# A change to a kernel

A Trainium2 kernel in raw Bass. Each change is traced through the code before it is run; then its result is given, and at the end why.

## The inputs

The reference program's inputs, by name, type and shape:

~~~text
x: float32 [64, 64, 256]
cond_64: float32 [64, 64]
fside_16xSxS_0: float32 [16, 64, 64]
mask_BxS_bf1: bool [64, 64]
mask_BxS_bk0: bool [64, 64]
L0_cond_g_norm: float32 [256]
L0_cond_Wq: float32 [256, 1024]
L0_cond_Wkv: float32 [256, 128]
L0_cond_q_scale: float32 [64]
L0_cond_k_scale: float32 [64]
L0_cond_null_attn_bias: float32 [16]
L0_cond_w0: float32 [1, 256]
L0_cond_b0: float32 [256]
L0_cond_g0: float32 [256]
L0_cond_w1: float32 [256, 256]
L0_cond_b1: float32 [256]
L0_cond_g1: float32 [256]
L0_cond_w2: float32 [256, 16]
L0_cond_b2: float32 [16]
L0_cond_Wout: float32 [1024, 256]
L0_cond_g_out: float32 [256]
L0_ffn_W_fc: float32 [1024, 256]
L0_ffn_W_proj: float32 [256, 1024]
L1_cond_g_in: float32 [256]
L1_cond_null_attn_bias: float32 [16]
L1_cond_Wq: float32 [256, 1024]
L1_cond_Wkv: float32 [256, 128]
L1_cond_Wo: float32 [1024, 256]
L1_cond_g_out: float32 [256]
L1_ffn_g1: float32 [256]
L1_ffn_g2: float32 [256]
L1_ffn_Wq: float32 [256, 256]
L1_ffn_Wkc: float32 [64, 256]
L1_ffn_Wvc: float32 [64, 256]
L1_ffn_Wo: float32 [256, 256]
L1_ffn_Wr: float32 [8, 256]
L1_ffn_expert_bias: float32 [8]
L1_ffn_sW1: float32 [256, 256]
L1_ffn_sW2: float32 [256, 256]
L1_ffn_sW3: float32 [256, 256]
L1_ffn_eW1: float32 [8, 256, 256]
L1_ffn_eW2: float32 [8, 256, 256]
L1_ffn_eW3: float32 [8, 256, 256]
~~~

## The kernel

This version passes the check below. Parts that the changes do not touch are left out, as marked.

~~~python
from contextlib import ExitStack
import concourse.bass as bass
import numpy as np
from concourse import mybir
F32 = mybir.dt.float32
F32R = mybir.dt.float32r
BF16 = mybir.dt.bfloat16
U8 = mybir.dt.uint8
I32 = mybir.dt.int32
ALU = mybir.AluOpType
ACT = mybir.ActivationFunctionType
AX = mybir.AxisListType
P = 128
SEQS, S, D = 64, 64, 256
TILES = SEQS * S // P
# ... lines 16 to 19 left out
KVN = 2 * DH + H
FF = 4 * D
FC = FF // P
G4 = 4
GROUPS = TILES // G4
GT = G4 * P
VP, VV = 4, 4
FIRST_LOADS, LAST_LOADS = 16 * 2, 16 * 5
V_USES = 64 * 2 * TILES // VV
LATE = 4
XFULL = 3
TURNED = 3
G2 = 2
QT = G2 * P
QBANKS = CH // 2
PAIRS = TILES // G2
HB = 4
CB = HB * DH // P
QKV = D + 2 * DH
E = 8
EP = E + 1
TOP_K = 2
ROUTED = TOP_K * TILES + E
SHARED_SLOT = 1
FIRST = TILES
# ... lines 45 to 52 stand in the diff
ROW = D + 8
REGION = SEQS * S + P
UNUSED = E * REGION
EW = 3 * KD * D
REL = dict(ln=1, act=2, Tp=3, T=4, mm=5, out=6)
WHOLE = 1.5 * 2.0 ** 23
ORDER = (SHARED_SLOT, 2, 3, 4, 0, 8, 5, 6, 7)
NEG = -1e30
LIF_STEPS, LIF_BETA, LIF_THRESHOLD = 5, 0.9, 1.0
FIRES = LIF_STEPS
def columns(*widths):
    at = 0
    for n in widths:
        yield at, n
        at += n
SMALL = KD + 2 * DH + 1 + H + 2 + 2 * DH
R_SMALL = 5 * D + KD * D + KD * H + 1
def spikes(y):
    one, mem, n = np.float32(1.0), np.float32(0.0), 0
    for _ in range(LIF_STEPS):
        reset = one if mem > np.float32(LIF_THRESHOLD) else np.float32(0.0)
        mem = np.float32(LIF_BETA) * mem + y - reset * np.float32(LIF_THRESHOLD)
        n += int(mem > np.float32(LIF_THRESHOLD))
    return n
def least_with(n):
    low, high = np.float32(0.0).view(np.int32), np.float32(2.0).view(np.int32)
    while high - low > 1:
        mid = (low + high) // 2
        low, high = (low, mid) if spikes(np.int32(mid).view(np.float32)) >= n else (mid, high)
    return float(np.int32(high).view(np.float32))
LEVELS = [least_with(n + 1) for n in range(LIF_STEPS)]
BLK = 2 * TILES
# ... lines 85 to 97 left out
def pipeline(eng, body, begun, ahead, behind, between=None):
    first, last = behind + 1, TILES - ahead
    first += first % 2
    last -= last % 2
    for i in range(begun, first):
        body(i, i % 2)
        if between:
            between(i)
    with eng.Fori(first // 2, last // 2) as pair:
        body(2 * pair, 0)
        body(2 * pair + 1, 1)
    for i in range(last, TILES + behind):
        body(i, i % 2)
        if between:
            between(i)
SPLIT_STEP = [-4, -3, -2, 0, 1, 2, 3, 4, 5] + list(range(10, 28))
def expert_steps(eng, step, first_half=None):
# ... lines 115 to 119 left out
    with eng.Fori((FIRST + 2 * BUFS) // BUFS, end // BUFS) as turn:
        for m in range(BUFS):
            step(BUFS * turn + m, m, "routed")
# ... lines 123 to 134 left out
def build(nc, a, out):
    ctx = ExitStack()
    with ctx:
# ... lines 138 to 168 left out
        def sem(name):
            if name not in sems:
                sems[name] = ctx.enter_context(nc.semaphore(name))
            return sems[name]
# ... lines 173 to 178 left out
        psT = ctx.enter_context(nc.psum_tensor("psT", [P, 2, 512], F32))
        psW = ctx.enter_context(nc.psum_tensor("psW", [P, 512], F32))
        psM = ctx.enter_context(nc.psum_tensor("psM", [P, 512], F32))
# ... lines 182 to 227 left out
        xfull = [sb("attw", "xfull0", [P, KD, P], F32), sb("end", "xfull1", [P, KD, P], F32),
                 [sb(where, f"xfull2{k}", [P, P], F32) for k, where in enumerate(("attw", "end"))]]
# ... lines 230 to 240 left out
        cT = [[sb(where, f"cT{i}{j}", [P, KD, GT], F32R) for j in range(2)] for i, where in enumerate(("ffn_work", "second_cT"))]
# ... lines 242 to 246 left out
        up_bank = (psW[:], psM[:])
# ... lines 248 to 254 left out
        bwr = sb("blk_w", "bwr", [P, KD, E], F32)
# ... lines 256 to 258 left out
        ebias = sb("const", "ebias", [P, E], F32)
# ... lines 260 to 277 left out
        be = sb("blk_w", "be", [P, HB, S], F32)
# ... lines 279 to 294 left out
        logits = sb("const", "logits", [P, TILES, E], F32)
        iota8 = sb("const", "iota8", [P, E], F32)
        before_f = sb("const", "before_f", [P, P], F32)
        before = sb("const", "before", [P, P], BF16)
        ones = sb("const", "ones", [P, P], BF16)
        top_w = [sb("const", f"top_w{i}", [P, TILES], F32) for i in range(TOP_K)]
# ... lines 301 to 303 left out
        rt = [sb("route2", f"rt{i}", [P, TILES, E], F32) for i in range(4)]
        rc = [sb("route", f"rc{i}", [P, TILES], F32) for i in range(5)]
        chosen = sb("route", "chosen", [P, TILES + 1, E], BF16)
        place_of = sb("route", "place_of", [P, TILES, E], F32)
        iota_rows = sb("route", "iota_rows", [P, TILES], F32)
        iota_tile = sb("route", "iota_tile", [P, ROUTED], F32)
        pos = sb("route", "pos", [P, TOP_K, TILES], F32)
        row_place = sb("route", "row_place", [P, TOP_K, TILES], I32)
        next_row = [sb("route", f"next_row{i}", [P, E], F32) for i in range(3)]
        blank_at = sb("route", "blank_at", [P, E], I32)
        n_tiles = sb("route", "n_tiles", [P, E], F32)
        end_tile = [sb("route", f"end_tile{i}", [P, E], F32) for i in range(2)]
# ... lines 316 to 327 left out
        by_end = nc.alloc_sbuf_tensor_at("by_end", [P, ROUTED, E], F32, offset=place["bias"][0] - 4 * K)
        slot_f = [sb("route", f"slot_f{i}", [P, ROUTED], F32) for i in range(2)]
        both = [nc.alloc_sbuf_tensor_at(f"both{i}", [P, G4, TOP_K, D], F32, offset=w_at + 24 * K + 8 * K * i) for i in range(GROUPS)]
        blank = rows[:, BUFS - 1, :]
        sorted_dram = nc.dram_tensor("sorted", (UNUSED + P, ROW), F32, kind="Internal").ap()
        results = nc.dram_tensor("results", (SEQS * S * TOP_K, D), F32, kind="Internal").ap()
# ... lines 334 to 355 left out
        r_rs = sb("relpos", "r_rs", [P, 2], F32)
        r_out = sb("relpos", "r_out", [H, P], F32)
        wn_tmp = sb("relpos", "wn_tmp", [P, H, DH], F32)
        first_q = nc.alloc_sbuf_tensor_at("first_q", [P, KD, INNER], F32, offset=rp + 24 * K)
        rel_dram = nc.dram_tensor("rel_bias", (H, S, P), F32, kind="Internal").ap()
        x_dram = a["x"].rearrange("(t p) d -> p t d", p=P)
        out_dram = out.rearrange("(t p) d -> p t d", p=P)
        LAYERS = (
            dict(n="a", done=0, cosine=True, mask="mask0", g="g_norm", wq="Wq0", wkv="Wkv0", wo="Wout0", nb="nb0"),
            dict(n="c", done=TILES, cosine=False, mask="mask1", g="g_in", wq="Wq1", wkv="Wkv1", wo="Wo1", nb="nb1"),
        )
        LOADED = {"a": 16, "c": 16 * 12}
        COUNTS = dict(loaded=LOADED["a"], braw=48, causal=2, nk=6 + KD, wn=KD, whi=2 * KD + 1,
                     wlo=KD + 1, mask=1)
        def nth(L, name, n):
            return n + COUNTS[name] if L["done"] else n
        def given_q(L):
            return first_q if L["cosine"] else raw_q
        def x_bank(t):
            return psT[:, t, 0:D] if t < 2 else psM[:, 0:D]
        def read_back(g):
            if g < VV:
                return sem(f"arrived{g}"), V_USES * (2 if g < 2 else 1) + 16
            return sem(f"y_in{g}"), 16
        def xf_bank(i):
# ... lines 381 to 389 stand in the diff
        block = ctx.enter_context(nc.Block())
        @block.sync
        def _(sp):
            def load_layer(L):
                ld = sem("l_loaded")
                if L["cosine"]:
                    sp.dma_start(small[:], a["small"]).then_inc(sem("f_loaded"), 16)
                    sp.dma_start(first_q[:], a[L["wq"]].rearrange("(k p) n -> p k n", p=P)).then_inc(sem("f_loaded"), 16)
                    sp.dma_start(r_small[:], a["r_small"]).then_inc(sem("rel_loaded"), 16)
                    sp.dma_start(wkvn[:, :, 0:2 * DH], a[L["wkv"]].rearrange("(k p) n -> p k n", p=P)).then_inc(ld, 16)
                    sp.dma_start(X[:, 4:TILES, :], x_dram[:, 4:TILES, :]).then_inc(sem("x_in1"), 16)
                    for b in range(2):
                        seq = a[L["mask"]].rearrange("(t b) j -> b t j", b=2)[b:b + 1]
                        for half in range(2):
                            row = half * S + b * (S // 2)
                            sp.dma_start(mask_w[row:row + S // 2, :, :], seq.to_broadcast([S // 2, TILES, S // 4])).then_inc(sem("d_loaded"), 16)
                    sp.dma_start(raw_o[:], a[L["wo"]].rearrange("(k p) n -> p k n", p=P)).then_inc(sem("d_loaded"), 16)
                    return
                sp.dma_start(gcol[:], a[L["g"]].rearrange("(k p) -> p k", p=P), allow_slow_non_contiguous=True).then_inc(ld, 16)
                sp.dma_start(nkb[:], a["null"][0:1, :].to_broadcast([P, DH])).then_inc(ld, 16)
                sp.dma_start(nvb[:], a["null"][1:2, :].to_broadcast([P, DH])).then_inc(ld, 16)
                for half in range(2):
                    sp.dma_start(nvcol[half * DH:(half + 1) * DH, :], a["null"][1:2, :].rearrange("o d -> d o"),
                                 allow_slow_non_contiguous=True).then_inc(ld, 16)
                for b in range(2):
# ... lines 415 to 421 left out
            def load_ffn(t):
# ... lines 423 to 425 left out
                elif t == TILES - 2:
                    sp.wait_ge(sem("t_sp"), TILES - G2)
                    sp.dma_start(raw_fc[:], a["Wfc"].rearrange("(k p) n -> p k n", p=P)).then_inc(sem("f_loaded"), 16)
            def load_block(t):
# ... lines 430 to 436 left out
                sp.dma_start(ebias[:], a["ebias"].rearrange("(o e) -> o e", o=1).to_broadcast([P, E])).then_inc(ld, 16)
# ... lines 438 to 468 left out
            def load_expert(p, slot, done):
                w13 = raw_w[:, slot, 1, 0:2 * KD * D].rearrange("p (k w n) -> p k w n", k=KD, w=2)
                for j, w in enumerate(("W1", "W3")):
# ... lines 472 to 482 left out
                        sp.dma_start(bvv[par][half * DH:(half + 1) * DH, b, :],
                                     v_all[b * S:(b + 1) * S, t, :]).then_inc(sem(f"arrived{par}"), 16)
            for t in range(2):
                spread_block_v(t, t)
            with sp.Fori(1, TILES // 2) as pair:
                spread_block_v(2 * pair, 0)
                spread_block_v(2 * pair + 1, 1)
            sp.wait_ge(sem("t_qp"), 2 * BLK + TILES)
            sp.wait_ge(sem("e_whi"), 3)
            load_expert(2, SHARED_SLOT + 2, sem("e_first"))
            sp.wait_ge(sem("const_pool"), BLANK)
            sp.dma_start(sorted_dram[UNUSED:UNUSED + P, :], blank).then_inc(sem("blanked"), 16)
            sp.wait_ge(sem("d_R"), TILES)
            sp.wait_ge(sem("d_lg"), TILES)
            sp.wait_ge(sem("d_xfa"), TILES)
            for p in (3, EP - 1, EP - 2):
                load_expert(p, (p + 1) % EP, sem("e_rest"))
            for p in range(4, EP - 2):
                load_expert(p, p + 1, sem("e_last"))
            def row_number(table, n, last):
                return nc.values_load_multi_w_load_instructions(
                    table[0:1, n:n + 1], engines=(mybir.EngineType.SP,), min_val=0, max_val=last,
                    skip_runtime_bounds_check_because="it is the first of 128 rows in an expert's region")[1][0]
            sp.wait_ge(sem("r_given"), 4)
            for e in range(E):
# ... lines 508 to 514 stand in the diff
                    sp.wait_ge(sem("e_idx"), r - BUFS + 1)
                at = row_number(tile_row, r, UNUSED)
                sp.dma_start(rows[:, r % BUFS, :], sorted_dram[bass.ds(at, P), :]).then_inc(sem(f"e_rows{r % BUFS}"), 16)
            for m in range(BUFS):
                sp.wait_ge(sem(f"e_stored{m}"), 16 * ROUTED // BUFS)
            for g in range(GROUPS):
                sp.dma_start(both[g][:].rearrange("p j k d -> p (j k d)"),
                             results.rearrange("(p g n) d -> g p (n d)", g=GROUPS, p=P)[g]).then_inc(read_back(g)[0], 16)
            for g in range(GROUPS):
                sp.wait_ge(sem("y_acc"), g + 1)
                sp.dma_start(out_dram[:, G4 * g:G4 * g + G4, :], X[:, G4 * g:G4 * g + G4, :]).then_inc(sem("stored"), 16)
            sp.wait_ge(sem("stored"), 16 * GROUPS)
        @block.gpsimd
        def _(pool):
            c = sem("const_pool")
            nc.gpsimd.memset(ident[:], 0.0).then_inc(c, 1)
            nc.gpsimd.memset(mhalf[:], -0.5).then_inc(c, 1)
            nc.gpsimd.memset(ln_eps[:], 1e-5).then_inc(c, 1)
            nc.gpsimd.memset(rms_eps[:], 1e-6).then_inc(c, 1)
            nc.gpsimd.iota(r_pos[:], pattern=[[0, 1]], base=S - 1, channel_multiplier=-1,
                           allow_small_or_imprecise_dtypes=True).then_inc(c, 1)
            nc.gpsimd.memset(before_f[:], 1.0).then_inc(c, 1)
            nc.gpsimd.memset(ones[:], 1.0).then_inc(c, 1)
            nc.gpsimd.memset(ind[:], 0.0).then_inc(c, 1)
            nc.gpsimd.memset(pick[:], 0.0).then_inc(c, 1)
# ... lines 540 to 652 left out
            def block_step(i, par):
# ... lines 654 to 675 left out
                if live(t):
                    mean_root(1, t, par, ss1, ms1, r1, "d_nx")
                t = i + 3
                if live(t):
                    pool.wait_ge(sem("d_X0"), t + 1)
                    nc.gpsimd.tensor_tensor(O[:, t, :], O[:, t, :], gout1[:], ALU.mult).then_inc(sem("d_X"), 1)
            def block_begins(i):
                if i == TILES + 1:
                    pool.wait_ge(sem("t_sp"), 2 * TILES)
                    nc.gpsimd.memset(blank, 0.0).then_inc(sem("const_pool"), 1)
                    pool.wait_ge(sem("const_pool"), CONSTANTS + 1)
                    nc.gpsimd.memset(blank[:, D:D + 1], float(NOWHERE)).then_inc(sem("const_pool"), 1)
                elif i == TILES + LATE - 2:
                    for n in range(-4, 1):
                        block_step(n, n % 2)
            attention(LAYERS[1], block_begins)
            def numbers(i):
                if i == 6:
                    pool.wait_ge(sem("t_oev"), 2 * TILES)
                    nc.gpsimd.memset(xf_all[:, :, D:ROW], 0.0).then_inc(sem("const_pool"), 1)
                    pool.wait_ge(sem("const_pool"), BLANK + 1)
                    nc.gpsimd.iota(xf_all[:, :, D], pattern=[[TOP_K, TILES]], base=0, channel_multiplier=TOP_K * TILES,
                                   allow_small_or_imprecise_dtypes=True).then_inc(sem("const_pool"), 1)
                elif i == 8:
                    pool.wait_ge(sem("t_bm"), TILES)
# ... lines 701 to 717 stand in the diff
                nc.gpsimd.indirect_dma_start(out=results, out_offset=bass.IndirectOffsetOnAxis(ap=idx[m][:], axis=0),
                                             in_=result[m][:], in_offset=None, bounds_check=SEQS * S * TOP_K - 1,
                                             oob_is_err=False).then_inc(sem(f"e_stored{m}"), 16)
            with pool.Fori(0, ROUTED // BUFS) as turn:
                for m in range(BUFS):
                    store_result(BUFS * turn + m, m)
        @block.scalar
        def _(act):
            def split_hi(L):
                n = L["n"]
                act.wait_ge(sem("l_loaded"), nth(L, "loaded", LOADED[n]))
                act.wait_ge(sem("l_wn"), nth(L, "wn", KD))
                for k in range(KD):
                    nc.scalar.activation(wkvn[:, k, :], wkvn[:, k, :], ACT.Copy, scale=gcol[:, k:k + 1]).then_inc(sem("l_whi"), 1)
            def split_q_hi(L, k):
                nc.scalar.activation(wq[0][:, k, :], given_q(L)[:, k, :], ACT.Copy, scale=gcol[:, k:k + 1]).then_inc(sem("l_whi"), 1)
            def split_out_hi():
                nc.scalar.activation(wout[0][:], raw_o[:], ACT.Copy).then_inc(sem("l_whi"), 1)
            def rel_silu(k):
                act.wait_ge(sem("rel_turn"), 5 * k + REL["ln"])
                nc.scalar.activation(r_h[:], r_h[:], ACT.Silu).then_inc(sem("rel_turn"), 1)
            def rel_transposed(k):
                act.wait_ge(sem("rel_turn"), 5 * k + REL["Tp"])
                nc.scalar.activation(r_hT[:], psW[:, 0:D], ACT.Copy).then_inc(sem("rel_turn"), 1)
            def attention(L, between):
# ... lines 743 to 756 left out
                def probabilities_out(t):
                    if live(t):
                        act.wait_ge(sem("t_pTp"), done + t + 1)
                        reach(act, sem("t_pv"), done + t)
                        nc.scalar.activation(pT[:], psT[:].rearrange("p a (c q) -> p (a c) q", q=P), ACT.Copy).then_inc(sem("t_pT"), 1)
                def output_hi(t):
                    if live(t):
                        reach(act, sem("t_wo"), done + t)
                        act.wait_ge(sem("t_pv"), done + t + 1)
                        for b in range(2):
                            nc.scalar.activation(oT[0][:, :, b * S:b * S + S], psT[:, b, :].rearrange("p (c q) -> p c q", q=S),
# ... lines 768 to 772 left out
                def step(i):
# ... lines 774 to 776 left out
                    if live(t):
                        act.wait_ge(sem("t_kTp"), done + t + 1)
                        reach(act, sem("t_sp"), done + t)
                        nc.scalar.activation(kT[:], psM[:, 0:P], ACT.Copy, scale=ksc[:, 0:1]).then_inc(sem("t_kT"), 1)
                        if L["cosine"] and t % G2 == 0:
                            act.wait_ge(sem("t_ssm"), i + 1)
                            reach(act, sem("t_qmx"), t // G2)
                            for half, bank in enumerate((psM, psW)):
                                ins = nc.scalar.activation(qss[:].rearrange("p j (c a) -> p j c a", a=2)[:, :, :, half],
                                                           bank[:, SS:512].rearrange("p (j c) -> p j c", c=CH), ACT.Copy)
# ... lines 787 to 789 left out
                    if live(t):
                        act.wait_ge(sem("t_kvp"), done + t + 1)
                        reach(act, sem("t_null"), done + t - SN + 1)
                        nc.scalar.activation(sn[t % SN][0:S, :], psM[0:S, 2 * DH:KVN], ACT.Copy)
                        for half in range(2):
                            nc.scalar.activation(sn[t % SN][S:P, :].rearrange("p (c a) -> p c a", a=2)[:, :, half],
                                                 psM[S:P, 2 * DH:KVN].rearrange("p (c a) -> p c a", a=2)[:, :, 1 - half], ACT.Copy)
                        if not L["cosine"]:
                            reach(act, sem("t_kTp"), done + t)
                            nc.scalar.activation(kn[:], psM[:, 0:DH].unsqueeze(1).to_broadcast([P, 2, DH]), ACT.Copy).then_inc(sem("t_kn"), 1)
                        reach(act, sem("t_vp"), done + t)
                        nc.scalar.activation(kvs[:], psM[:, 0:2 * DH], ACT.Copy).then_inc(sem("t_kvs"), 1)
# ... lines 802 to 823 left out
                    if not L["cosine"] and i == TILES + LATE - 2:
                        for n in range(-4, -1):
                            block_step(n, n % 2)
                    elif not L["cosine"] and i == TILES + LATE - 1:
                        block_step(-1, 1)
                        block_step(0, 0)
# ... lines 830 to 854 left out
            def ffn_in_hi(g, par):
                act.wait_ge(sem("f_cTp"), g + 1)
                reach(act, sem("f_up"), FC * (g - 1))
                nc.scalar.activation(cT[par][0][:], psT[:], ACT.Copy).then_inc(sem("f_chi"), 1)
            def second_layer(i):
# ... lines 860 to 865 left out
                elif i == 0:
                    act.wait_ge(sem("d_loaded"), LAST_LOADS)
                    split_out_hi()
                elif i == TILES - 2:
                    act.wait_ge(sem("f_loaded"), FIRST_LOADS + 32)
                    nc.scalar.activation(wpr[0][:], raw_pr[:], ACT.Copy).then_inc(sem("f_whi"), 1)
                elif i == TILES + 1:
# ... lines 873 to 889 left out
            def ffn(g, par, last=False):
                for f in range(FC):
# ... lines 892 to 898 left out
                    elif last and f == 3:
                        split_q_hi(LAYERS[1], 1)
                    elif last and f == 4:
                        split_hi(LAYERS[1])
                    elif last and f == 5:
# ... lines 904 to 920 left out
            def block_step(i, par):
# ... lines 922 to 928 left out
                if live(t):
                    act.wait_ge(sem("t_pv"), BLK + t + 1)
                    reach(act, sem("t_wo"), BLK + t)
                    nc.scalar.activation(boT[0][:], psM[:, 0:D].rearrange("p (k q) -> p k q", q=P), ACT.Copy).then_inc(sem("t_ohi"), 1)
                t = i - 4
                if live(t):
                    act.wait_ge(sem("t_pTp"), BLK + t + 1)
                    reach(act, sem("t_pv"), BLK + t)
                    nc.scalar.activation(bpT[:], psT[:, 1, 0:D].rearrange("p (k q) -> p k q", q=P), ACT.Copy).then_inc(sem("t_pT"), 1)
# ... lines 938 to 943 left out
                if live(t):
                    nc.scalar.activation(xf_all[:, t, 0:D], xf[:], ACT.Copy).then_inc(sem("d_xfa"), 1)
# ... lines 946 to 950 left out
                if live(t):
                    act.wait_ge(sem("t_qTp"), t + 1)
                    reach(act, sem("t_sp"), BLK + t)
                    nc.scalar.activation(bqT[:], psT[:, 0, 0:D].rearrange("p (k q) -> p k q", q=P), ACT.Copy)
                    nc.scalar.activation(bkT[:], psT[:, 0, D:D + P], ACT.Copy, scale=float(DH) ** -0.5).then_inc(sem("t_kT"), 1)
# ... lines 956 to 975 left out
            def split_expert(n, part):
                if (n, part) == (0, 0):
                    act.wait_ge(sem("e_first"), 2 * 48)
                elif (n, part) == (2, 0):
                    act.wait_ge(sem("e_first"), 3 * 48)
                elif (n, part) == (3, 0):
                    act.wait_ge(sem("e_rest"), 3 * 48)
                elif (n, part) == (5, 0):
                    act.wait_ge(sem("e_rest"), 3 * 48)
                elif (n, part) == (6, 0):
# ... lines 986 to 990 left out
            def expert_step(i, m, shared=None):
# ... lines 992 to 998 left out
                if kind(t, shared):
                    act.wait_ge(sem("e_xTp"), t + 1)
                    reach(act, sem("e_up"), t - 1)
                    nc.scalar.activation(exT[par][0][:], psT[:, 1, 0:D].rearrange("p (k q) -> p k q", q=P), ACT.Copy).then_inc(sem("e_xhi"), 1)
                t = i - 4
                if kind(t, shared) == "routed":
                    act.wait_ge(sem("e_dn"), t + 1)
                    n = (m - 4 - FIRST) % BUFS
                    reach(act, sem(f"e_stored{n}"), stored(t - FIRST, n))
                    nc.scalar.activation(result[n][:], psW[:, 0:D], ACT.Copy).then_inc(sem("e_out"), 1)
                t = i - 3
                if kind(t, shared):
                    act.wait_ge(sem("e_hTp"), t + 1)
                    reach(act, sem("e_dn"), t)
                    nc.scalar.activation(ehT[0][:], psT[:, 0, 0:D].rearrange("p (k q) -> p k q", q=P), ACT.Copy).then_inc(sem("e_hhi"), 1)
            def first_half(i):
                if i in BELOW:
                    b = BELOW.index(i)
                    tiles = slice(*BATCHES[b])
                    act.wait_ge(sem("r_exp_in"), b + 1)
                    nc.scalar.activation(rt[0][:, tiles, :], rt[0][:, tiles, :], ACT.Exp).then_inc(sem("r_exp"), 1)
                elif i == ENDS:
                    act.wait_ge(sem("r_exp_in"), 3)
                    nc.scalar.activation(rc[4][:], rc[4][:], ACT.Exp).then_inc(sem("r_exp"), 1)
                for piece in range(3 * EP):
                    if SPLIT_STEP[piece] == i:
                        split_expert(piece // 3, piece % 3)
# ... lines 1026 to 1032 stand in the diff
                act.wait_ge(*read_back(g))
                for k in ((0, 1) if g % 2 else (1,)):
                    for j in range(G4):
                        t = G4 * g + j
                        ins = nc.scalar.activation(both[g][:, j, k, :], both[g][:, j, k, :], ACT.Copy, scale=top_w[k][:, t:t + 1])
                ins.then_inc(sem("y_scaled"), 1)
            expert_steps(act, expert_step, first_half)
            for g in range(GROUPS):
                scale_results(g)
        @block.vector
        def _(dve):
            def null_key(L):
                n = L["n"]
                dve.wait_ge(sem("l_loaded"), nth(L, "loaded", LOADED[n]))
                nk = sem("l_nk")
                if L["cosine"]:
                    nc.vector.tensor_tensor(junk[:], nkb[:], nkb[:], ALU.mult).then_inc(nk, 1)
                    nc.vector.tensor_tensor(qsrow[:], qsrow[:], ksrow[:], ALU.mult).then_inc(nk, 1)
                    nc.vector.tensor_tensor(ksc[:], ksc[:], qsc[:], ALU.mult).then_inc(nk, 1)
                    dve.wait_ge(nk, nth(L, "nk", 3))
                    nc.vector.tensor_reduce(tiny[:, 0:1], junk[:], AX.X, ALU.add).then_inc(nk, 1)
                    nc.vector.tensor_scalar(ksc[:], ksc[:], float(DH) ** 0.5, None, ALU.mult)
                    dve.wait_ge(nk, nth(L, "nk", 4))
                    nc.vector.tensor_scalar(tiny[:, 1:2], tiny[:, 0:1], 1e-24, None, ALU.max).then_inc(sem("nk_turn"), 1)
                    dve.wait_ge(sem("nk_turn"), 2)
                    nc.vector.tensor_scalar(nkb[:], nkb[:], tiny[:, 2:3], float(DH) ** 0.5, ALU.mult, ALU.mult).then_inc(nk, 1)
# ... lines 1059 to 1099 left out
            def attention(L, start, between):
                done = L["done"]
                def output_lo(t):
                    if live(t):
                        reach(dve, sem("t_wo"), done + t)
                        for b in range(2):
                            dve.wait_ge(sem("t_ohi"), 2 * (done + t) + b + 1)
                            nc.vector.scalar_tensor_tensor(oT[1][:, :, b * S:b * S + S], psT[:, b, :].rearrange("p (c q) -> p c q", q=S),
                                                           nvcol[:, 0:1], oT[0][:, :, b * S:b * S + S].bitcast(F32),
                                                           ALU.add, ALU.subtract).then_inc(sem("t_olo"), 1)
# ... lines 1110 to 1258 left out
            def second_layer(i):
                if i == 0:
                    masks(LAYERS[0])
                elif i == 1:
                    split_out_lo(LAYERS[0])
                elif i == TILES - 1:
                    dve.wait_ge(sem("f_whi"), 1)
                    nc.vector.tensor_tensor(wpr[1][:], raw_pr[:], wpr[0][:].bitcast(F32), ALU.subtract).then_inc(sem("f_wlo"), 1)
                elif i == TILES + 1:
# ... lines 1268 to 1271 left out
                elif i == TILES + LATE - 2:
# ... lines 1273 to 1281 left out
            def ffn_in_lo(g, par):
                dve.wait_ge(sem("f_chi"), g + 1)
                nc.vector.tensor_tensor(cT[par][1][:], psT[:], cT[par][0][:].bitcast(F32), ALU.subtract).then_inc(sem("f_clo"), 1)
# ... lines 1285 to 1339 left out
            def block_step(i, par):
# ... lines 1341 to 1364 left out
                if live(t):
                    dve.wait_ge(sem("t_ohi"), 2 * BLK + t + 1)
                    nc.vector.tensor_tensor(boT[1][:], psM[:, 0:D].rearrange("p (k q) -> p k q", q=P),
                                            boT[0][:].bitcast(F32), ALU.subtract).then_inc(sem("t_olo"), 1)
# ... lines 1369 to 1384 left out
                if live(t):
                    dve.wait_ge(sem("d_r2"), t + 1)
                    reach(dve, sem("d_xfTp"), t)
                    reach(dve, sem("d_xfa"), t)
# ... lines 1389 to 1399 left out
            def last_group(i):
# ... lines 1401 to 1404 left out
                if i == TILES + 1:
                    dve.wait_ge(sem("t_oev"), TILES + 8)
                    block_step(-4, 0)
# ... lines 1408 to 1415 left out
                elif i == TILES + LATE - 2:
                    for n in (-3, -2, -1, 0):
                        block_step(n, n % 2)
# ... lines 1419 to 1436 left out
            def below_maximum(b):
                low, high = BATCHES[b]
                tiles = slice(low, high)
                dve.wait_ge(sem("d_lg"), high)
# ... lines 1441 to 1447 left out
            def wide(v, b):
                low, high = BATCHES[b]
                return v[:, low:high].unsqueeze(2).to_broadcast([P, high - low, E])
            def every_tile(v, b):
                low, high = BATCHES[b]
                return v.unsqueeze(1).to_broadcast([P, high - low, E])
            def probabilities(b):
                tiles = slice(*BATCHES[b])
# ... lines 1456 to 1459 left out
            def choose(b, n):
                tiles = slice(*BATCHES[b])
# ... lines 1462 to 1466 left out
                then(nc.vector.scalar_tensor_tensor(left, left, float(E), index, ALU.mult, ALU.add))
                then(nc.vector.tensor_reduce(expert, left, AX.X, ALU.min))
                then(nc.vector.tensor_tensor(is_it, index, expert.unsqueeze(2).to_broadcast([P, tiles.stop - tiles.start, E]), ALU.is_equal))
# ... lines 1470 to 1483 left out
            ends = end_tile[(E.bit_length() - 1) % 2]
            def places(b):
                low, high = BATCHES[b]
                tiles = slice(low, high)
# ... lines 1488 to 1490 left out
                for k in range(TOP_K):
# ... lines 1492 to 1494 left out
                nc.vector.tensor_copy(row_place[:, :, tiles], pos[:, :, tiles]).then_inc(sem("r_placed"), 1)
                then(nc.vector.tensor_tensor(next_row[b + 1][:], total, next_row[b][:], ALU.add))
            def tile_ends():
                by_rows = rt[0][:].rearrange("p t e -> p (t e)").rearrange("p (e n) -> p e n", e=E)
                then(nc.vector.tensor_copy(blank_at[:], next_row[2][:]))
                then(nc.vector.tensor_tensor(next_row[2][:], next_row[2][:], next_row[0][:], ALU.subtract))
                then(nc.vector.tensor_tensor(by_rows, next_row[2][:].unsqueeze(2).to_broadcast([P, E, TILES]),
                                             iota_rows[:].unsqueeze(1).to_broadcast([P, E, TILES]), ALU.is_gt))
                then(nc.vector.tensor_reduce(end_tile[0][:], by_rows, AX.X, ALU.add))
                e_src, step = 0, 1
                while step < E:
                    nc.vector.tensor_copy(end_tile[1 - e_src][:, 0:step], end_tile[e_src][:, 0:step])
                    then(nc.vector.tensor_tensor(end_tile[1 - e_src][:, step:E], end_tile[e_src][:, step:E],
                                                 end_tile[e_src][:, 0:E - step], ALU.add))
                    e_src, step = 1 - e_src, 2 * step
            def tile_slots():
                begun = ends[:].unsqueeze(1).to_broadcast([P, ROUTED, E])
                then(nc.vector.tensor_tensor(by_end[:], iota_tile[:].unsqueeze(2).to_broadcast([P, ROUTED, E]), begun, ALU.is_ge))
# ... lines 1513 to 1519 left out
                then(nc.vector.tensor_scalar(slot_f[1][:], tile_expert[:], float(E - 1), -float(EP), ALU.is_ge, ALU.mult))
# ... lines 1521 to 1526 left out
            def expert_step(i, m, shared=None):
# ... lines 1528 to 1534 left out
                if kind(t, shared):
                    dve.wait_ge(sem("e_xhi"), t + 1)
                    nc.vector.tensor_tensor(exT[par][1][:], psT[:, 1, 0:D].rearrange("p (k q) -> p k q", q=P),
# ... lines 1538 to 1544 left out
                    nc.vector.tensor_tensor(x, psW[:, 0:D], x, ALU.add).then_inc(sem("e_out"), 1)
                t = i - 3
                if kind(t, shared):
                    dve.wait_ge(sem("e_hhi"), t + 1)
                    nc.vector.tensor_tensor(ehT[1][:], psT[:, 0, 0:D].rearrange("p (k q) -> p k q", q=P),
                                            ehT[0][:].bitcast(F32), ALU.subtract).then_inc(sem("e_hlo"), 1)
            def first_half(i):
                if i in BELOW:
                    below_maximum(BELOW.index(i))
                elif i in FIRST_CHOICE:
                    probabilities(FIRST_CHOICE.index(i))
                    choose(FIRST_CHOICE.index(i), 0)
                elif i in SECOND_CHOICE:
                    choose(SECOND_CHOICE.index(i), 1)
                elif i in PLACES:
                    places(PLACES.index(i))
                elif i == ENDS:
                    tile_ends()
                elif i == SLOTS:
                    tile_slots()
                elif i == TOP_WEIGHTS:
                    top_weights()
                for piece in range(3 * EP):
                    if SPLIT_STEP[piece] == i:
                        split_expert(piece // 3, piece % 3)
# ... lines 1570 to 1576 stand in the diff
            pipeline(dve, block_step, 2, 4, BEHIND, merged)
            def sum_results(g):
                x = X[:, G4 * g:G4 * g + G4, :]
                dve.wait_ge(*read_back(g))
                if g % 2:
                    dve.wait_ge(sem("y_scaled"), g + 1)
                    nc.vector.tensor_tensor(x, x, both[g][:, :, 0, :], ALU.add).then_inc(sem("y_half"), 1)
                else:
                    for j in range(G4):
                        t = G4 * g + j
                        ins = nc.vector.scalar_tensor_tensor(X[:, t, :], both[g][:, j, 0, :], top_w[0][:, t:t + 1], X[:, t, :], ALU.mult, ALU.add)
                    ins.then_inc(sem("y_half"), 1)
                    dve.wait_ge(sem("y_scaled"), g + 1)
                dve.wait_ge(sem("y_half"), g + 1)
                nc.vector.tensor_tensor(x, x, both[g][:, :, 1, :], ALU.add).then_inc(sem("y_acc"), 1)
            expert_steps(dve, expert_step, first_half)
            dve.wait_ge(sem("e_out"), ROUTED + TILES)
            for g in range(GROUPS):
                sum_results(g)
        @block.tensor
        def _(pe):
            def attention(L, between):
                done = L["done"]
                first_bank = QBANKS * PAIRS * (done // TILES)
                def query_bank(i, cc):
# ... lines 1602 to 1609 left out
                    for h in range(2):
                        c = 2 * n + h
                        for k in range(KD):
                            for j, (u, w) in enumerate(PASSES):
# ... lines 1614 to 1616 left out
                def query_squares(i):
# ... lines 1618 to 1622 left out
                    for cc in range(2):
                        for h in range(2):
                            for j in range(G2):
                                for half in range(2):
                                    for b in range(2):
                                        at = SS + j * CH + 2 * (n + cc) + h
                                        f = slice(half * DH, half * DH + DH)
                                        mm = nc.tensor.matmul((psM, psW)[half][b * S:b * S + S, at:at + 1],
# ... lines 1631 to 1633 left out
                def probabilities_turned(t):
                    if live(t):
                        pe.wait_ge(sem("t_pn"), done + t + 1)
                        reach(pe, sem("t_olo"), 2 * (done + t))
                        for c in range(CH):
                            mm = nc.tensor.transpose(psT[:, c // 4, c % 4 * P:c % 4 * P + P],
                                                     pn[t % 2][:, 2 * c:2 * c + 2, :].rearrange("p a j -> p (a j)"), ident[:])
                        mm.then_inc(sem("t_pTp"), 1)
                def step(i):
# ... lines 1643 to 1647 left out
                    if live(t):
                        pe.wait_ge(sem("t_kn"), done + t + 1)
                        nc.tensor.transpose(psM[:, 0:P], kn[:].rearrange("p a d -> p (a d)"), ident[:]).then_inc(sem("t_kTp"), 1)
                    query_bank(i, 0)
                    t = i
                    if live(t):
                        g, at = t // G2, slice(t % G2 * P, t % G2 * P + P)
                        reach(pe, sem("t_kT"), done + t)
# ... lines 1656 to 1659 left out
                        for k in range(KD):
                            mm = nc.tensor.matmul(psM[:, 0:KVN], xfull[2][k][:] if t % XFULL == 2 else xfull[t % XFULL][:, k, :], wkvn[:, k, :],
# ... lines 1662 to 1670 left out
                    if L["cosine"] and i == TILES + LATE - 1:
                        pe.wait_ge(sem("t_olo"), 2 * TILES)
                        ffn_in(0)
                    if not L["cosine"] and i == TILES + LATE - 1:
                        block_step(0, 0)
                    t = i - LATE
                    if live(t):
# ... lines 1678 to 1681 left out
                        for u in range(2):
                            if u:
                                pe.wait_ge(sem("t_olo"), 2 * (done + t) + 2)
# ... lines 1685 to 1690 left out
                    if live(t):
                        g, at = t // G2, t % G2 * P
                        reach(pe, sem("t_left"), done + t)
                        pe.wait_ge(sem("t_kT"), done + t + 1)
# ... lines 1695 to 1714 left out
                    if live(t):
                        pe.wait_ge(sem("t_pT"), done + t + 1)
                        pe.wait_ge(sem(f"arrived{t % VV}"), v_there(done, t))
                        for b in range(2):
                            for half in range(2):
                                f = slice(half * S, half * S + S)
                                slot = slice((half ^ b) * S, (half ^ b) * S + S)
                                mm = nc.tensor.matmul(psT[f, b, :], vv[t % VV][slot, b, :], pT[slot, :, b * S:b * S + S],
# ... lines 1723 to 1753 left out
            def ffn_in(g):
                pe.wait_ge(sem("f_c0"), g + 1)
                reach(pe, sem("f_clo"), g)
                for k in range(KD):
                    for j in range(G4):
                        mm = nc.tensor.transpose(psT[:, k, j * P:j * P + P], c0[:, j, k * P:k * P + P], ident[:])
# ... lines 1760 to 1765 left out
            def ffn_up(g, par, f):
# ... lines 1767 to 1770 left out
                for k in range(KD):
                    for j, (u, w) in enumerate(PASSES):
# ... lines 1773 to 1775 left out
            def ffn_down(g, par, f):
# ... lines 1777 to 1780 left out
                for t in range(G4):
                    for j, (u, w) in enumerate(PASSES):
# ... lines 1783 to 1786 left out
            def ffn(g, par, last=False):
                for f in range(FC - 2):
# ... lines 1789 to 1792 left out
                    elif f == FC - 4:
# ... lines 1794 to 1817 left out
            def block_step(i, par):
                t = i - 6
                if live(t):
                    pe.wait_ge(sem("t_olo"), 2 * BLK + t + 1)
# ... lines 1822 to 1824 left out
                    for c in range(CB):
                        for j, (u, w) in enumerate(PASSES):
# ... lines 1827 to 1830 left out
                if live(t):
                    vpar = (par + 1) % 2
                    apart(pe, (sem("t_pT"), BLK + t + 1),
                              (sem(f"arrived{vpar}"), V_USES + spread(t, vpar)),
                              (sem("t_olo"), 2 * BLK + t))
                    o = psM[:, 0:D].rearrange("p (c b q) -> p c b q", b=2, q=S)
# ... lines 1837 to 1843 left out
                if live(t):
                    apart(pe, (sem("t_kT"), BLK + t + 1),
# ... lines 1846 to 1855 left out
                if live(t):
                    pe.wait_ge(sem("t_pn"), BLK + t + 1)
                    reach(pe, sem("t_pT"), BLK + t)
                    for c in range(CB):
                        mm = nc.tensor.transpose(psT[:, 1, c * P:c * P + P],
# ... lines 1861 to 1883 left out
                if live(t):
                    pe.wait_ge(sem("t_kn"), BLK + t + 1)
                    reach(pe, sem("t_kT"), BLK + t)
                    for c in range(CB):
                        nc.tensor.transpose(psT[:, 0, c * P:c * P + P], bq[:, c * P:c * P + P], ident[:])
                    nc.tensor.transpose(psT[:, 0, D:D + P], bk[:].rearrange("p a d -> p (a d)"), ident[:]).then_inc(sem("t_qTp"), 1)
                t = i - 1
                if live(t):
                    pe.wait_ge(sem("t_xlo"), BLK + t + 1)
                    reach(pe, sem("t_vp"), BLK + t)
                    for k in range(KD):
                        for j, (u, w) in enumerate(PASSES):
# ... lines 1896 to 1915 left out
            def expert_step(i, m, shared=None):
# ... lines 1917 to 1927 left out
                if kind(t, shared):
# ... lines 1929 to 1932 left out
                    else:
                        tile = xf_all[:, tokens(t), :]
                        if isinstance(t, int) and t < BEGUN:
                            pe.wait_ge(sem("d_xfa"), t + 1)
# ... lines 1937 to 1939 left out
                    for k in range(KD):
                        mm = nc.tensor.transpose(psT[:, 1, k * P:k * P + P], tile[:, k * P:k * P + P], ident[:])
                    mm.then_inc(sem("e_xTp"), 1)
                t = i - 4
                if kind(t, shared):
# ... lines 1945 to 1949 left out
                    for c in range(KD):
                        for j, (u, w) in enumerate(PASSES):
# ... lines 1952 to 1955 left out
                if kind(t, shared):
                    pe.wait_ge(sem("e_h"), t + 1)
                    reach(pe, sem("e_hlo"), t)
                    for c in range(KD):
                        mm = nc.tensor.transpose(psT[:, 0, c * P:c * P + P], eh[other][:, c * P:c * P + P], ident[:])
                    mm.then_inc(sem("e_hTp"), 1)
                t = i - 1
                if kind(t, shared):
                    if isinstance(t, int) and t == 0:
                        pe.wait_ge(sem("d_xff"), MERGE - 9)
                        pe.wait_ge(sem("t_vp"), BLK + TILES)
                    if isinstance(t, int) and t in (0, FIRST):
                        pe.wait_ge(sem("e_wlo"), 3 * EP if t else 3)
                    pe.wait_ge(sem("e_xlo"), t + 1)
                    reach(pe, sem("e_h"), t - 1)
                    for k in range(KD):
                        for j, (u, w) in enumerate(PASSES):
                            mm = nc.tensor.matmul(psQ[:, other, :], exT[other][u][:, k, :], weights[:, bass.ds(w13_at + w * EW + 2 * k * D, 2 * D)],
                                                  start=(k == 0 and j == 0), stop=(k == KD - 1 and j == 2))
                    mm.then_inc(sem("e_up"), 1)
            def first_half(i):
                if i == BEGUN:
                    pe.wait_ge(sem("d_xfa"), TILES)
                if i in RANK:
                    rank(RANK.index(i))
# ... lines 1981 to 1988 stand in the diff
                    mm = nc.tensor.matmul(bank[:, t + 1:n + 1, :], ones[:], chosen[:, low + t:low + t + 1, :].to_broadcast([P, n - t, E]),
                                          start=False, stop=(t == n - 1), skip_group_check=True)
                mm.then_inc(sem("r_ranked"), 1)
# ... lines 1992 to 1997 stand in the diff
def layout(inputs):
    c = np.ascontiguousarray
    i = {k: np.asarray(v) for k, v in inputs.items()}
    both_orders = lambda v: c(np.stack([v, v.reshape(CH, 2)[:, ::-1].reshape(H)]))
    first = lambda name, s: c(np.concatenate([i[s][None], i[name]], axis=0).transpose(0, 2, 1))
    rows = lambda v: np.broadcast_to(v.reshape(1, -1), (P, v.size))
    by_part = lambda v: v.reshape(KD, P, -1).transpose(1, 0, 2).reshape(P, -1)
    twice = lambda v: np.tile(v.reshape(DH, 1), (P // DH, 1))
    null = i["cond_64"][0:2]
    q_scale, k_scale = i["L0_cond_q_scale"].reshape(DH), i["L0_cond_k_scale"].reshape(DH)
    small = np.concatenate([by_part(i["L0_cond_g_norm"]), rows(null[0]), rows(null[1]), twice(null[1]),
                            np.repeat(both_orders(i["L0_cond_null_attn_bias"]), S, axis=0), twice(k_scale), twice(q_scale),
                            rows(k_scale), rows(q_scale)], axis=1)
    r_small = np.concatenate([rows(i[f"L0_cond_{n}"]) for n in ("w0", "b0", "g0", "b1", "g1")]
                             + [by_part(i["L0_cond_w1"]), by_part(i["L0_cond_w2"]), np.resize(i["L0_cond_b2"], (P, 1))], axis=1)
    return {
        "x": c(i["x"].reshape(SEQS * S, D)), "null": c(i["cond_64"]), "fside": c(i["fside_16xSxS_0"]),
        "mask0": c(i["mask_BxS_bf1"]).view(np.int32), "mask1": c(i["mask_BxS_bk0"]).view(np.int32),
        "small": c(small), "r_small": c(r_small), "Wq0": c(i["L0_cond_Wq"]), "Wkv0": c(i["L0_cond_Wkv"]),
        "Wout0": c(i["L0_cond_Wout"]),
        "g_out0": c(i["L0_cond_g_out"]), "Wfc": c(i["L0_ffn_W_fc"].T), "Wproj": c(i["L0_ffn_W_proj"].T),
        "g_in": c(i["L1_cond_g_in"]), "nb1": both_orders(i["L1_cond_null_attn_bias"]), "Wq1": c(i["L1_cond_Wq"]),
        "Wkv1": c(i["L1_cond_Wkv"]), "Wo1": c(i["L1_cond_Wo"]), "g_out1": c(i["L1_cond_g_out"]),
        "g1": c(i["L1_ffn_g1"]), "g2": c(i["L1_ffn_g2"]),
        "Wqkv": c(np.concatenate([i["L1_ffn_Wq"], i["L1_ffn_Wkc"], i["L1_ffn_Wvc"]], axis=0).T),
# ... lines 2023 to 2036 left out
~~~

## The check

Each version is built for the chip and then run in the instruction-level simulator with its race detector on. The run must end, and the outputs must be finite and agree with the reference within bounds. A version can fail by a data race, a semaphore race, a deadlock, NaN or inf, wrong values, a read of memory that it has not written, or a refusal by the build. The simulator fills memory that was never written with NaN and refuses most reads of bytes that still belong to an earlier tile. The race detector takes semaphore waits and drains, with what follows from them, as order. Queue order serves between TensorE's matmuls and transposes, except in the row-tile case below; on another engine it does not order a compute instruction's write after an earlier compute instruction's read, whatever the distance. It also counts as data races, when nothing orders them, two engines on one PSUM bank and 32-partition quadrant, reads included; two matmuls from different row tiles of one tiling mode into one bank and quadrant; and two Pool instructions in which different Q7 cores both read or both write the same 16 partitions, the cores being counted from each operand's start partition. A wait on an engine's compute instruction covers its earlier compute instructions. Most reads of SBUF or PSUM bytes last written under another tensor's name are refused, padding included.

## Change 1, to the kernel above

~~~diff
--- before.py
+++ after.py
@@ -45,8 +45,9 @@
 MERGE = TILES + 4
 BEHIND = 10
 BEGUN = TILES + BEHIND - MERGE
-BATCHES = ((0, 3 * TILES // 4), (3 * TILES // 4, TILES))
-BELOW, FIRST_CHOICE, SECOND_CHOICE, RANK, PLACES = (-3, 5), (-2, 6), (-1, 7), (1, 8), (2, 9)
+BATCHES = ((0, 20), (20, TILES))
+BELOW, FIRST_CHOICE, SECOND_CHOICE, RANK, PLACES = (-6, 5), (-5, 6), (-4, 7), (-2, 8), (-1, 9)
+IN_FLIGHT = 2
 ENDS, SLOTS, TOP_WEIGHTS = 10, 11, 12
 NOWHERE = 1 << 20
 BUFS = 8
@@ -381,9 +382,12 @@
             return psS[:, 0, 0:D] if isinstance(i, int) and i >= MERGE else psQ[:, 0, D:2 * D]
         def logit_bank(i):
             return psS[:, 1, 0:E] if isinstance(i, int) and i >= MERGE else psW[:, D:D + E]
+        def rank_columns(b):
+            n = BATCHES[b][1] - BATCHES[b][0]
+            return (psM[:] if b else psT[:, 0, :])[:, 0:(n + 1) * E]
         def rank_bank(b):
             n = BATCHES[b][1] - BATCHES[b][0]
-            v = psM[:, 0:(n + 1) * E].rearrange("p (t e) -> p t e", e=E)
+            v = rank_columns(b).rearrange("p (t e) -> p t e", e=E)
             return v[:, 0:n, :], v[:, n, :]
         def swapped(v):
             return v[S:P].rearrange("p (c a) j -> p c a j", a=2)
@@ -508,7 +512,8 @@
                 at = row_number(blank_at, e, UNUSED - P)
                 sp.dma_start(sorted_dram[bass.ds(at, P), :], blank).then_inc(sem("blanked"), 16)
             sp.wait_ge(sem("blanked"), 16 * (E + 1))
-            sp.wait_ge(sem("x_sent"), 16 * TOP_K * TILES)
+            for n in range(IN_FLIGHT):
+                sp.wait_ge(sem(f"x_sent{n}"), 16 * TOP_K * TILES // IN_FLIGHT)
             for r in range(ROUTED):
                 if r >= BUFS:
                     sp.wait_ge(sem("e_xTp"), FIRST + r - BUFS + 1)
@@ -701,17 +706,25 @@
                     for what, step, n in ((iota8, 1, E), (iota_rows, P, TILES), (iota_tile, 1, ROUTED)):
                         nc.gpsimd.iota(what[:], pattern=[[step, n]], base=0, channel_multiplier=0,
                                        allow_small_or_imprecise_dtypes=True).then_inc(sem("const_pool"), 1)
-            pipeline(pool, block_step, 1, 4, 10, numbers)
+                elif TILES + 4 <= i < TILES + 7:
+                    send_tile(i - TILES - 4)
             def send(t, k):
+                n, turn = (TOP_K * t + k) % IN_FLIGHT, (TOP_K * t + k) // IN_FLIGHT
+                if turn:
+                    pool.wait_ge(sem(f"x_sent{n}"), 16 * turn)
                 nc.gpsimd.indirect_dma_start(out=sorted_dram, out_offset=bass.IndirectOffsetOnAxis(ap=row_place[:, k, t:t + 1], axis=0),
                                              in_=xf_all[:, t, :], in_offset=None, bounds_check=UNUSED - 1,
-                                             oob_is_err=False).then_inc(sem("x_sent"), 16)
-            for b, (low, high) in enumerate(BATCHES):
-                pool.wait_ge(sem("r_placed"), b + 1)
-                pool.wait_ge(sem("d_xfa"), high)
-                for t in range(low, high):
-                    for k in range(TOP_K):
-                        send(t, k)
+                                             oob_is_err=False).then_inc(sem(f"x_sent{n}"), 16)
+            def send_tile(t):
+                for b, (low, high) in enumerate(BATCHES):
+                    if t == low:
+                        pool.wait_ge(sem("r_placed"), b + 1)
+                        pool.wait_ge(sem("d_xfa"), high)
+                for k in range(TOP_K):
+                    send(t, k)
+            pipeline(pool, block_step, 1, 4, 10, numbers)
+            for t in range(3, TILES):
+                send_tile(t)
             def store_result(r, m):
                 apart(pool, (sem("e_idx"), r + 1),
                             (sem("e_out"), FIRST + r + 1))
@@ -1026,7 +1039,7 @@
             def merged(i):
                 if i >= MERGE:
                     expert_step(i - MERGE, (i - MERGE) % BUFS, kind(i - MERGE, None))
-                if i >= TILES:
+                if i >= TILES - 4:
                     first_half(i - MERGE)
             pipeline(act, block_step, 1, 4, BEHIND, merged)
             def scale_results(g):
@@ -1570,7 +1583,7 @@
             def merged(i):
                 if i >= MERGE:
                     expert_step(i - MERGE, (i - MERGE) % BUFS, kind(i - MERGE, None))
-                if i >= TILES:
+                if i >= TILES - 4:
                     first_half(i - MERGE)
             block_step(1, 1)
             dve.wait_ge(sem("t_oev"), 2 * TILES)
@@ -1981,8 +1994,11 @@
             def rank(b):
                 low, high = BATCHES[b]
                 n = high - low
-                bank = psM[:, 0:(n + 1) * E].rearrange("p (t e) -> p t e", e=E)
-                pe.wait_ge(sem("t_olo"), 2 * BLK + TILES)
+                bank = rank_columns(b).rearrange("p (t e) -> p t e", e=E)
+                if b == 0:
+                    pe.wait_ge(sem("t_kT"), BLK + TILES)
+                else:
+                    pe.wait_ge(sem("t_olo"), 2 * BLK + TILES)
                 pe.wait_ge(sem("r_given"), b + 2)
                 nc.tensor.matmul(bank, before[:], chosen[:, low:high + 1, :], start=True, stop=False, skip_group_check=True)
                 for t in range(n):
@@ -1992,6 +2008,7 @@
             def merged(i):
                 if i >= MERGE:
                     expert_step(i - MERGE, (i - MERGE) % BUFS, kind(i - MERGE, None))
+                if i >= TILES - 4:
                     first_half(i - MERGE)
             pipeline(pe, block_step, 1, 4, BEHIND, merged)
             expert_steps(pe, expert_step, first_half)
~~~

### Trace

1. The hunks in order, with TILES = 32, MERGE = 36, BEHIND = 10, E = 8.
   - Constants: batches become tiles 0–19 and 20–31. The first batch's five stages move to steps -6, -5, -4, -2, -1. IN_FLIGHT = 2 is new.
   - `rank_columns`: batch 0's ranks move from `psM` to `psT[:, 0, :]`, and batch 1 stays in `psM`.
   - SP: one wait on `x_sent` becomes waits on `x_sent0` and `x_sent1`.
   - Pool: sends alternate over two semaphores, and tiles 0–2 are sent inside the pipeline at i = 36, 37, 38.
   - ACT and DVE `merged`: `first_half` starts at i = 28 instead of 32.
   - PE `rank`: the new bank, and a `t_kT` wait for batch 0.
   - PE `merged`: `first_half` runs from i = 28 instead of 36.

2. Does `between` reach all the new steps? In `pipeline` with ahead 4 and behind 10, `first` = 12 and `last` = 28, so the unrolled tail covers i = 28..41. Steps -6, -5, -4, -2, -1 are i = 30, 31, 32, 34, 35, all in that tail. At i = 28 and 29 the argument is -8 and -7, which matches nothing. SPLIT_STEP -4 falls at i = 32 as before. On PE, i = 34 now calls `first_half(-2)`, which is rank(0), and `i == BEGUN` is not met there. Every stage is called once.

3. Does the early start wait on logits that come too late? `below_maximum(0)` now runs after `block_step(30)` and waits `d_lg` >= 20. The deepest stage of a 10-behind pipeline handles tile i - 10, so tile 19 is handled by i = 29. Formerly it ran at i = 33 with a limit of 24, which needs tile 23, also reached at i = 33. The new slack is one step larger. ACT's Exp follows at i = 30, then the choices at 31 and 32, rank at 34 and places at 35. The spacing between these is unchanged (1, 1, 2, 1). No engine waits there for a later step of another engine.

4. Shape of rank(0): n = 20, so 21 * 8 = 168 fp32 columns, which lie in one 512-column bank. The call `chosen[:, low:high + 1, :]` reads slots 0..20, and column n gives the total only if slot 20 holds zero then. Batch 1's second choice writes slot 20 at i = 43 (step 7). DVE reaches this after `places(0)` at i = 35, which consumes the rank result. Slot 20 is thus still as initialised; the initialisation of `chosen` is in left-out lines. For b = 1 it is 13 * 8 = 104 columns in `psM`, reading slots 20..32 of a 33-slot tensor.

5. Bank `psT[:, 0]`: who used it last before PE's i = 34? The printed block code puts the query and key transposes there, columns 0:D and D:D+P, and ACT copies both out, the second with `.then_inc(sem("t_kT"), 1)`. The new wait is `pe.wait_ge(sem("t_kT"), BLK + TILES)`, thus tile 31's key copy, the last in the block. A wait on an engine's compute instruction covers its earlier compute instructions, so the `bqT` read is closed too. The block's pT transposes use `psT[:, 1]`, another bank. The Trainium skill's PSUM page makes collisions a matter of bank and quadrant, so bank 1 traffic is harmless. Could the wait hang? ACT's copy needs only transposes PE issued before rank(0), so it does not.

6. Is `psT[:, 0]` reused before DVE reads the ranks? Later printed writers are the expert transposes `nc.tensor.transpose(psT[:, 0, c * P:...], eh[other]...)`. The expert tiles start at i = 36, with up-projection at stage -1, so the first of these follows i = 36. Before it stands `pe.wait_ge(sem("e_h"), t + 1)`. The increment of `e_h` stands in left-out lines; if it sits on DVE, DVE has already passed places(0) at i = 35, and the wait closes the read. The printed `reach(pe, sem("e_h"), t - 1)` before overwriting `psQ` shows that `e_h` marks a reader of PSUM, hence not Pool. The exT transposes use bank 1.

7. The `start=True` of rank(0) clears written-bits over bank 0 of `psT`. The PSUM page states that this clears bits in that bank only. The printed block uses there are transposes, which accumulate nothing, so no open group is lost. Following rank matmuls use `start=False` over columns already written. The first matmul writes all 168 columns, so accumulation is right.

8. Removed wait: batch 0 no longer waits `t_olo` at 2 * BLK + TILES, which guarded `psM`. Batch 0 no longer touches `psM`; batch 1 keeps the wait, and its `else` branch shows that.

9. Pool at i = 36: `send_tile(0)` waits `r_placed` >= 1 and `d_xfa` >= 20. DVE's places(0) belongs to i = 35, PE's rank to 34, and tile 19's `d_xfa` to about i = 29. Pool has issued its `block_step(36)` first, so nothing at 35 depends on a blocked Pool step. Steps 37 and 38 send tiles 1 and 2. The loop after the pipeline sends 3..31, with t = 20 meeting `t == low` and waiting `r_placed` >= 2. No tile is doubled or missed.

10. Semaphore counts: the send number is 2t + k, n = k and turn = t. Send (0, 0) and (0, 1) wait nothing; (1, 0) waits `x_sent0` >= 16; (31, 1) waits `x_sent1` >= 496. Each semaphore has one DMA outstanding, so a wait is met only by full completion. Ends are 32 * 16 = 512, and SP waits 16 * 64 // 2 = 512 on each. That agrees, with no shared in-flight count.

11. Data of the early sends: `xf_all[:, t, :]` includes columns D:ROW, written by Pool at i = 6, column D + 1 being rewritten by DVE's first choice, covered by `r_placed`, and columns 0:D from ACT, covered by `d_xfa`. The Pool iota of `iota8` at i = 8 comes after those. ACT's later `xf_all` writes and DVE's later `row_place` columns are for other tiles.

12. Does moving DVE's `rt` writes from i = 33 to i = 30 overlap older bytes? `rt` is in place "route2", whose neighbours are in left-out lines. Pool already fills "route" at i = 8 after `t_bm`, which shows that region free early; for "route2" the printed lines settle nothing either way.

13. Weighing: no printed line yields a fault. The riskiest new access is rank(0) in `psT` bank 0, closed before by the `t_kT` wait and after by `e_h`. The residual doubt is the lifetime under "route2". The forecast is that the version passes.

Verdict before the run: it passes the check (chance of passing: 75 in 100).

### Result

The version passed the check.

## Why change 1 passed

A near version failed with a semaphore race:

~~~text
SemaphoreRace: Pool (I-3201) waits for semaphore $130 x_sent >= 16, which can be met by Pool (I-3187) (incremented it to 16) and also by Pool (I-3190) (incremented it to 32): on hardware the wait may pass after either.
~~~

From that version to this one:

~~~diff
--- before.py
+++ after.py
@@ -513,5 +513,6 @@
                 sp.dma_start(sorted_dram[bass.ds(at, P), :], blank).then_inc(sem("blanked"), 16)
             sp.wait_ge(sem("blanked"), 16 * (E + 1))
-            sp.wait_ge(sem("x_sent"), 16 * TOP_K * TILES)
+            for n in range(IN_FLIGHT):
+                sp.wait_ge(sem(f"x_sent{n}"), 16 * TOP_K * TILES // IN_FLIGHT)
             for r in range(ROUTED):
                 if r >= BUFS:
@@ -709,10 +710,10 @@
                     send_tile(i - TILES - 4)
             def send(t, k):
-                before_it = TOP_K * t + k - IN_FLIGHT + 1
-                if before_it > 0:
-                    pool.wait_ge(sem("x_sent"), 16 * before_it)
+                n, turn = (TOP_K * t + k) % IN_FLIGHT, (TOP_K * t + k) // IN_FLIGHT
+                if turn:
+                    pool.wait_ge(sem(f"x_sent{n}"), 16 * turn)
                 nc.gpsimd.indirect_dma_start(out=sorted_dram, out_offset=bass.IndirectOffsetOnAxis(ap=row_place[:, k, t:t + 1], axis=0),
                                              in_=xf_all[:, t, :], in_offset=None, bounds_check=UNUSED - 1,
-                                             oob_is_err=False).then_inc(sem("x_sent"), 16)
+                                             oob_is_err=False).then_inc(sem(f"x_sent{n}"), 16)
             def send_tile(t):
                 for b, (low, high) in enumerate(BATCHES):
~~~

The place most easily broken is the throttle on Pool's scatter DMAs. At most IN_FLIGHT = 2 are to be outstanding, so each send must wait for the one two before it. In the near version all sends shared one semaphore: `pool.wait_ge(sem("x_sent"), 16 * before_it)`. At the third send (t = 1, k = 0) `before_it` is 2 - 2 + 1 = 1, so Pool waits for 16 while two DMAs are in flight. The message says that this wait "can be met by Pool (I-3187) ... and also by Pool (I-3190)": 16 does not tell which one finished.

Here `n, turn = (TOP_K * t + k) % IN_FLIGHT, (TOP_K * t + k) // IN_FLIGHT` gives each of the two slots its own semaphore, and `pool.wait_ge(sem(f"x_sent{n}"), 16 * turn)` waits for all earlier sends of that slot. Only one increment of a given `x_sent{n}` is pending at a time, so each value has one source. SP's final waits, 16 * 2 * 32 // 2 = 512 each, match 32 sends per slot.

The message reports the fault, and the Trainium skill's DMA page states the rule: one semaphore per in-flight slot, not one per stream.

On a chip. No chip run of this version is shown, and a pass in the simulator leaves that open.

The trace in hindsight. Step 10 decided it: "Each semaphore has one DMA outstanding", with waits of 16 at t = 1, 496 at t = 31 and 512 at the end, all of which recount. Step 13 nevertheless named the `psT` rank bank as riskiest, where the near version broke on the send semaphores.

Step 5's reason, that ACT's copy "needs only transposes", leaves out the printed `reach(act, sem("t_sp"), BLK + t)` that stands before that copy.

Step 6 rested on a guess: "if it sits on DVE", the increment of `e_h` being left out. Steps 4 and 12 rested on left-out lines for the first writing of `chosen` and for the region "route2". The pass settles these doubts for the simulator's check only.

To carry over. When a change lets a queue keep several DMAs in flight and waits for an earlier one, check that each increment the wait does not count is ordered after the wait or after the increments it counts; a semaphore of its own for each slot in flight, as here, gives that.
